# A change to a kernel

A Trainium2 kernel in raw Bass. Each change is traced through the code before it is run; then its result is given, and at the end why.

## The inputs

From the reference program:

~~~python
kernel_name = 'mk_xattn_ffn_d2_seqx_r8_a53b1b'
~~~

The reference program's inputs, by name, type and shape:

~~~text
x: float32 [16, 128, 256]
ctx_1024: float32 [16, 128, 128]
fside_BxSx2_0: float32 [16, 128, 2]
mask_BxS2_bf1: bool [16, 128]
L0_xattn_Wq: float32 [256, 256]
L0_xattn_Wkv: float32 [128, 512]
L0_xattn_Wout: float32 [256, 256]
L0_xattn_bout: float32 [256]
L0_ffn_w_gate: float32 [1024, 256]
L0_ffn_w_up: float32 [1024, 256]
L0_ffn_w_down: float32 [256, 1024]
L1_xattn_Wq: float32 [256, 2048]
L1_xattn_Wk: float32 [128, 1024]
L1_xattn_Wv: float32 [128, 1024]
L1_xattn_Wo: float32 [2048, 256]
L1_ffn_w_gate: float32 [704, 256]
L1_ffn_w_up: float32 [704, 256]
L1_ffn_w_down: float32 [256, 704]
L1_ffn_up_reorder_index: int32 [256]
L1_ffn_down_reorder_index: int32 [704]
~~~

## The kernel

This version passes the check below. Parts that the changes do not touch are left out, as marked.

~~~python
from contextlib import ExitStack
import concourse.bass as bass
from concourse import mybir
F32 = mybir.dt.float32
BF16 = mybir.dt.bfloat16
F32R = mybir.dt.float32r
I32 = mybir.dt.int32
ALU = mybir.AluOpType
ACT = mybir.ActivationFunctionType
AXX = mybir.AxisListType.X
P = 128
TILES = 16
D = 256
DC = D // P
CTX = 128
BANK = 512
# ... lines 17 to 30 left out
NG1 = H1 // G1
# ... lines 32 to 34 left out
I1 = 704
# ... lines 36 to 38 left out
def ge(eng, sem, value):
    if isinstance(value, int) and value <= 0:
        return
    eng.wait_ge(sem, value)
def known(eng, value):
    return value if isinstance(value, int) else eng.to_reg(value)
def steps(eng, step, last, peel=4):
# ... lines 46 to 52 left out
def is_front(s):
    return not isinstance(s, int) or s < TILES
def is_back(s, lag):
    return not isinstance(s, int) or 0 <= s - lag < TILES
class Chain:
    def __init__(self, eng, sem, per_tile=0, tile=0):
        self.eng, self.sem, self.at, self.n = eng, sem, per_tile * tile, 0
# ... lines 60 to 67 left out
    def sem(self, name):
        self.sems.append(self.nc.alloc_semaphore(name))
        return self.sems[-1]
# ... lines 71 to 74 left out
    def bank(self, n, width=1):
        return self.psum[:, n * BANK:(n + width) * BANK]
# ... lines 77 to 105 left out
class RopeTables:
    def __init__(self, nc, core, ctx, cosx, sinx):
        def sb(name, shape):
            return ctx.enter_context(nc.sbuf_tensor("rt_" + name, shape, F32))
# ... lines 110 to 147 left out
        def sb(where, name, shape, dt=F32):
            return where.enter_context(nc.sbuf_tensor("tw_" + name, shape, dt))
# ... lines 150 to 182 left out
class Attention0Buffers:
    def __init__(self, nc, core, ctx):
        def sb(name, shape, dt=F32):
            return ctx.enter_context(nc.sbuf_tensor("a0_" + name, shape, dt))
# ... lines 187 to 208 left out
def attention0(nc, core, X, stats, mean, rstd, cosx, sinx, ident, identb, mask4, maskq, ctxT_dram, buffers, ternary):
    with ExitStack() as ctx:
        def sb(name, shape, dt=F32):
            return ctx.enter_context(nc.sbuf_tensor("a0_" + name, shape, dt))
        def sem(name):
            return core.sem("a0_" + name)
# ... lines 215 to 227 left out
        PT = sb("PT", [P, 4, BANK])
# ... lines 229 to 238 left out
        xnT_ready, v_ready, qkTb_ready, exp_done, oT_ready, attT_ready, k_hi_ready, q_hi_ready, KS_ready, QT_ready = (
            sem(n) for n in ("xnT_ready", "v_ready", "qkTb_ready", "exp_done", "oT_ready", "attT_ready", "k_hi_ready", "q_hi_ready",
                             "KS_ready", "QT_ready"))
        xnT_made, qk_made, v_made, qkT_made, KG_made, QG_made, s_made, st_made, pv_made, o_made, attT_made, out_made = (
            sem(n) for n in ("xnT_made", "qk_made", "v_made", "qkT_made", "KG_made", "QG_made", "s_made", "st_made", "pv_made",
# ... lines 244 to 251 left out
        with nc.Block() as block:
# ... lines 253 to 263 left out
            def _(pool):
                def step(s, p):
# ... lines 266 to 276 left out
                    if is_front(s):
                        ge(pool, q_hi_ready, s + 1)
                        nc.gpsimd.tensor_tensor(QR[:, p, :, 1, :], rot[:, 0, :, :], QR[:, p, :, 0, :], ALU.subtract).then_inc(q_lo_ready, 1)
                        ge(pool, k_hi_ready, s + 1)
                        nc.gpsimd.tensor_tensor(KR[:, p, :, 2, :], rot[:, 1, :, :], KR[:, p, :, 0, :], ALU.subtract).then_inc(k_lo_ready, 1)
# ... lines 282 to 285 left out
            def _(dve):
# ... lines 287 to 298 left out
                def step(s, p):
                    A, B, C, late = is_front(s), is_back(s, 1), is_back(s, 2), is_back(s, 3)
                    f, m, k, t, r = s, s - 1, s - 2, s - 3, 1 - p
                    if A:
                        ge(dve, xnT_made, f - 1)
                        nc.vector.tensor_scalar(xn[:, p, :], X[:, f, :], mean[:, bass.ds(f, 1)], rstd[:, bass.ds(f, 1)],
                                                ALU.subtract, ALU.mult).then_inc(xn_ready, 1)
# ... lines 306 to 368 left out
            def _(act):
                def exp_group(k, g):
                    ge(act, st_made, NG0 * k + g + 1)
                    ge(act, pv_made, NG0 * k + g - 3)
                    nc.scalar.activation(PT[:, g % 4, :], ST[g % 2], ACT.Exp, scale=SCALE0).then_inc(exp_done, 1)
                def keys(f, p, half):
# ... lines 375 to 377 left out
                    nc.scalar.activation(KS[:, p, 4 * half:4 * half + 4, :].rearrange("p g k -> p (g k)"), QK, ACT.Copy).then_inc(KS_ready, 1)
                def step(s, p):
                    A, B, C, late = is_front(s), is_back(s, 1), is_back(s, 2), is_back(s, 3)
                    f, m, k, t, r = s, s - 1, s - 2, s - 3, 1 - p
                    if A:
                        ge(act, xnT_made, f + 1)
                        ge(act, qk_made, f - 1)
                        nc.scalar.activation(xnT[:, p, :, :].rearrange("p c t -> p (c t)"), xnT_ps, ACT.Copy).then_inc(xnT_ready, 1)
                    if B:
                        ge(act, v_made, m + 1)
                        ge(act, pv_made, NG0 * (m - 1))
                        nc.scalar.activation(V[:, r, :, 0:HD0], V_ps.rearrange("p (h d) -> p h d", d=HD0), ACT.Copy).then_inc(v_ready, 1)
                    if late:
                        ge(act, attT_made, t + 1)
                        ge(act, out_made, t)
                        nc.scalar.activation(attT[:, :, :].rearrange("p c t -> p (c t)"), out_ps, ACT.Copy).then_inc(attT_ready, 1)
# ... lines 394 to 396 left out
                    if A:
# ... lines 398 to 400 left out
                        nc.scalar.activation(qkTb[:, p, :, :].rearrange("p c t -> p (c t)"), QK, ACT.Copy).then_inc(qkTb_ready, 1)
                        ge(act, QG_made, 2 * (f - 1))
                        nc.scalar.activation(QR[:, p, :, 0:3:2, :].bitcast(F32R), rot[:, 0, :, :].unsqueeze(2).to_broadcast([P, NG0, 2, 32]),
                                             ACT.Copy).then_inc(q_hi_ready, 1)
                    if C:
                        exp_group(k, 3)
                    if A:
                        ge(act, KG_made, 2 * (f - 1))
                        nc.scalar.activation(KR[:, p, :, 0:2, :].bitcast(F32R), rot[:, 1, :, :].unsqueeze(2).to_broadcast([P, NG0, 2, 32]),
                                             ACT.Copy).then_inc(k_hi_ready, 1)
# ... lines 411 to 419 left out
                    if C:
                        ge(act, pv_made, NG0 * (k + 1))
                        ge(act, o_made, k)
                        nc.scalar.activation(OT[:, :], O, ACT.Copy).then_inc(oT_ready, 1)
                    if B:
                        for half in range(2):
# ... lines 426 to 429 left out
                            nc.scalar.activation(QT[:, 4 * half:4 * half + 4, :].rearrange("p g k -> p (g k)"), ST[half], ACT.Copy).then_inc(QT_ready, 1)
                steps(act, step, TILES + 2)
            @block.tensor
            def _(pe):
                def scores(f, p, g):
# ... lines 435 to 440 left out
                    nc.tensor.matmul(S[g % 2], qkTb[:, p, c, :], KD[:, p, c, G0 * gg:G0 * (gg + 1), :].rearrange("p h k -> p (h k)"),
                                     start=True, stop=True).then_inc(s_made, 1)
                def shifted(k, q, g):
# ... lines 444 to 452 left out
                    nc.tensor.matmul(ST[g % 2], KS[:, q, g, :], QS[:, g, :, :].rearrange("p h n -> p (h n)"),
                                     start=True, stop=True).then_inc(st_made, 1)
# ... lines 455 to 483 left out
                def step(s, p):
# ... lines 485 to 512 left out
                    for g in range(NG0):
# ... lines 514 to 517 left out
                        if late and g == 1:
# ... lines 519 to 521 left out
                            last.then_inc(out_made, 1)
# ... lines 523 to 543 left out
def feed_forward0(nc, core, X, stats, mean, rstd, ident, identb, hadamard_dram, Wg, Wu, Wd, wscale, prefetch):
    with ExitStack() as ctx:
        def sb(name, shape, dt=F32):
            return ctx.enter_context(nc.sbuf_tensor("f0_" + name, shape, dt))
        def sem(name):
            return core.sem("f0_" + name)
# ... lines 550 to 583 left out
        xnT_made, y_made, qT_made, gu_made, hT_made, z_made, qhT_made, down_made = (
            sem(n) for n in ("xnT_made", "y_made", "qT_made", "gu_made", "hT_made", "z_made", "qhT_made", "down_made"))
# ... lines 586 to 594 left out
        with nc.Block() as block:
# ... lines 596 to 602 left out
            def _(pool):
                def step(s, p):
                    if is_back(s, 2):
# ... lines 606 to 611 left out
                        nc.gpsimd.tensor_tensor(o[:, :, 1, :], a[:, :, 0, :], a[:, :, 1, :], ALU.subtract).then_inc(z2_ready, 1)
                steps(pool, step, TILES + 1)
            @block.vector
            def _(dve):
                nc.vector.tensor_scalar(wsg[:, :], wscale[:, :], 1.0 / 127, None, ALU.mult).then_inc(wsg_ready, 1)
                dve.wait_ge(wsg_ready, 1)
                def hidden(t, r, half):
# ... lines 619 to 621 left out
                    nc.vector.scalar_tensor_tensor(h[:, r, BANK * half:BANK * (half + 1)], up_ps[half], gs[:, r, 1:2],
                                                   gate[:, half, :], ALU.mult, ALU.mult).then_inc(h_ready, 1)
                def step(s, p):
                    b, c, d, e = s - 1, s - 2, s - 3, s - 4
                    if is_front(s):
                        ge(dve, xnT_made, s - 1)
                        nc.vector.tensor_scalar(xn[:, p, :], X[:, s, :], mean[:, bass.ds(s, 1)], rstd[:, bass.ds(s, 1)],
                                                ALU.subtract, ALU.mult).then_inc(xn_ready, 1)
                    if is_back(s, 4):
# ... lines 631 to 634 left out
                    if is_back(s, 3):
# ... lines 636 to 643 left out
                    if is_back(s, 3):
                        ge(dve, z3_ready, d + 1)
                        ge(dve, qhT_made, d)
                        nc.vector.tensor_scalar(qh[:, :], z3[:, :], RND, 127.0, ALU.subtract, ALU.min).then_inc(qh_ready, 1)
                    if is_back(s, 1):
                        hidden(b, 1 - p, 0)
                    if is_front(s):
# ... lines 651 to 660 left out
                        nc.vector.tensor_scalar(q[:, :], up[:, :], RND, 127.0, ALU.subtract, ALU.min).then_inc(q_ready, 1)
                    if is_back(s, 2):
                        ge(dve, z_made, 2 * c + 2)
                        ge(dve, z0_ready, c + 1)
                        ge(dve, z2_ready, c)
                        nc.vector.tensor_tensor(z1[:, 0:BANK], z0[:, :], z_ps, ALU.add)
                        nc.vector.tensor_tensor(z1[:, BANK:], z0[:, :], z_ps, ALU.subtract).then_inc(z1_ready, 1)
                    if is_back(s, 1):
# ... lines 669 to 671 left out
            def _(act):
# ... lines 673 to 676 left out
                def hidden_turned(t, half):
                    ge(act, hT_made, 2 * t + half + 1)
                    ge(act, z_made, 2 * (t - 1) + half + 1)
                    nc.scalar.activation(hT[:, half, :, :].rearrange("p c t -> p (c t)"), hT_ps, ACT.Copy).then_inc(hT_ready, 1)
                def step(s, p):
                    b, c, d = s - 1, s - 2, s - 3
                    if is_front(s):
                        ge(act, xnT_made, s + 1)
                        ge(act, y_made, s)
                        nc.scalar.activation(xnT[:, :, :].rearrange("p c t -> p (c t)"), xnT_ps, ACT.Copy).then_inc(xnT_ready, 1)
                    if is_back(s, 2):
                        hidden_turned(c, 0)
                    if is_back(s, 1):
                        silu(b, 1 - p, 0)
                    if is_back(s, 2):
                        ge(act, z_made, 2 * c + 1)
                        ge(act, z1_ready, c)
                        nc.scalar.activation(z0[:, :], z_ps, ACT.Copy).then_inc(z0_ready, 1)
                        hidden_turned(c, 1)
                    if is_back(s, 1):
                        silu(b, 1 - p, 1)
                    if is_back(s, 3):
                        ge(act, qhT_made, d + 1)
                        ge(act, down_made, d)
                        nc.scalar.activation(qhT[:, :, :].rearrange("p c t -> p (c t)"), qhT_ps, ACT.Copy).then_inc(qhT_ready, 1)
                    if is_front(s):
                        ge(act, qT_made, s + 1)
                        ge(act, gu_made, 2 * (s - 1))
                        nc.scalar.activation(qT[:, p, :, :].rearrange("p c t -> p (c t)"), qT_ps, ACT.Copy).then_inc(qT_ready, 1)
                steps(act, step, TILES + 2)
            @block.tensor
            def _(pe):
# ... lines 709 to 716 left out
                def rotate_hidden(t, half):
# ... lines 718 to 725 left out
                    last.then_inc(z_made, 1)
                def gate_up(t, r, half):
# ... lines 728 to 730 left out
                    for W, ps in ((Wg, gate_ps), (Wu, up_ps)):
                        for c in range(DC):
                            last = nc.tensor.matmul(ps[half], qT[:, r, c, :], W[:, c, BANK * half:BANK * (half + 1)],
                                                    start=(c == 0), stop=(c == DC - 1))
                    last.then_inc(gu_made, 1)
                def step(s, p):
                    front, B, C, D_ = is_front(s), is_back(s, 1), is_back(s, 2), is_back(s, 3)
# ... lines 738 to 785 left out
def head_matrices(nc, core, WqT, WkT, WvT, Wo, A, C):
    made, a_copied, c_copied = (core.sem("hm_" + n) for n in ("made", "a_copied", "c_copied"))
    with nc.Block() as block:
# ... lines 789 to 803 left out
        def _(act):
            for n in range(8):
                act.wait_ge(made, n + 1)
                nc.scalar.activation(A[:, n // 4, 4 * (n % 4):4 * (n % 4) + 4, :].rearrange("p h c -> p (h c)"), core.bank(n), ACT.Copy).then_inc(a_copied, 1)
# ... lines 808 to 812 left out
def attention1(nc, core, X, stats, mean, rstd, ident, row0, ones, ctxT_dram, ctx_dram, maskT_dram, mask_dram, scratch_dram,
               A, C, fp8, ins):
    with ExitStack() as ctx:
        def sb(name, shape, dt=F32):
            return ctx.enter_context(nc.sbuf_tensor("a1_" + name, shape, dt))
        def sem(name):
            return core.sem("a1_" + name)
        mask8 = sb("mask8", [P, TILES], mybir.dt.uint8)
        maskrow8 = sb("maskrow8", [1, TILES * P], mybir.dt.uint8)
        mcol = sb("mcol", [P, TILES])
        mrow = sb("mrow", [1, TILES, P], BF16)
        mcolcur = sb("mcolcur", [P, 2, 1])
        mcur = sb("mcur", [P, 2, P], BF16)
        cT = sb("cT", [P, 2, P])
        cTb = sb("cTb", [P, 2, P], BF16)
# ... lines 828 to 845 stand in the diff
        stats_made, mcur_zeroed = sem("stats_made"), sem("mcur_zeroed")
        den_placed, rden_stored, rden_spread = sem("den_placed"), sem("rden_stored"), sem("rden_spread")
        xn_ready, cTb_ready, YTb_ready, max_done, nmax_ready, den_held, rden_ready, x_added = (
            sem(n) for n in ("xn_ready", "cTb_ready", "YTb_ready", "max_done", "nmax_ready", "den_held", "rden_ready", "x_added"))
        mcur_ready, zn_ready = sem("mcur_ready"), sem("zn_ready")
        xnT_ready, YT_ready, exp_done, Z_ready, den_ready, nmaxT_ready = (
            sem(n) for n in ("xnT_ready", "YT_ready", "exp_done", "Z_ready", "den_ready", "nmaxT_ready"))
        xnT_made, YT_made, s_made, st_made, z_made, den_made, nmaxT_made, out_made = (
            sem(n) for n in ("xnT_made", "YT_made", "s_made", "st_made", "z_made", "den_made", "nmaxT_made", "out_made"))
        YT_ps = [core.bank(0), core.bank(1)]
        S_ps = [core.bank(2), core.bank(3)]
        ST_ps = [core.bank(4), core.bank(5)]
        Z_ps = core.bank(6)
# ... lines 859 to 862 left out
        with nc.Block() as block:
            @block.sync
            def _(sp):
                sp.dma_start(mask8[:, :], maskT_dram).then_inc(mask_loaded, 16)
                sp.dma_start(maskrow8[:, :], mask_dram.rearrange("(a b) k -> a (b k)", a=1)).then_inc(mask_loaded, 16)
                fp8.load(sp, ins)
                sp.wait_ge(sh_zeroed, 1)
                def step(s, p):
                    if is_front(s):
                        one = known(sp, s + 1)
                    if is_back(s, 2):
                        zn = known(sp, NG1 * (s - 1))
                    if is_back(s, 1):
# ... lines 876 to 879 left out
                    if is_front(s):
                        ge(sp, nmaxT_ready, one)
                        sp.dma_start(SH[0:1, p, :], nmaxT[:, p, :]).then_inc(sh_placed[p], 16)
                    if is_back(s, 1):
# ... lines 884 to 886 left out
                        if is_back(s, 2):
                            ge(sp, zn_ready, zn)
                        sp.dma_start(RB[:, :, :].rearrange("p g n -> p (g n)"),
                                     scratch_dram[1 - p].rearrange("(a n) -> a n", a=1).to_broadcast([P, H1 * P])).then_inc(rden_spread, 16)
                steps(sp, step, TILES)
            @block.gpsimd
            def _(pool):
                nc.gpsimd.memset(mcur[:, :, :].rearrange("p a n -> p (a n)"), 0.0).then_inc(mcur_zeroed, 1)
                fp8.pad(pool)
                pool.wait_ge(mcur_zeroed, 1)
                pool.wait_ge(mask_ready, 1)
                def step(s, p):
                    if is_front(s):
                        ge(pool, s_made, NG1 * (s - 1))
                        ge(pool, z_made, NG1 * (s - 1))
                        pool.dma_start(cT[:, p, :], ctxT_dram[s, :, :]).then_inc(ctx_loaded[p], 16)
                        pool.dma_start(c[:, p, :], ctx_dram[s, :, :]).then_inc(ctx_loaded[p], 16)
                        ge(pool, exp_done, NG1 * (s - 1))
                        nc.gpsimd.tensor_copy(mcolcur[:, p, :], mcol[:, bass.ds(s, 1)])
# ... lines 906 to 918 stand in the diff
                dve.wait_ge(mask_loaded, 32)
                nc.vector.tensor_scalar(mcol[:, :], mask8[:, :], 1.0, -MASKED, ALU.subtract, ALU.mult)
                nc.vector.tensor_scalar(mrow[:, :, :].rearrange("p b k -> p (b k)"), maskrow8[:, :], 1.0, -MASKED, ALU.subtract, ALU.mult).then_inc(mask_ready, 1)
                def maxima(s, p, g):
                    if g == 0:
                        ge(dve, nmaxT_made, s - 1)
                    ge(dve, s_made, NG1 * s + g + 1)
                    nc.vector.tensor_reduce(nmax[:, p, G1 * g:G1 * (g + 1)], S_ps[g % 2].rearrange("p (h k) -> p h k", h=G1),
                                            AXX, ALU.max, negate=True).then_inc(max_done, 1)
                def step(s, p):
                    if is_front(s):
                        ge(dve, xnT_made, s - 1)
                        nc.vector.tensor_scalar(xn[:, p, :], X[:, s, :], mean[:, bass.ds(s, 1)], rstd[:, bass.ds(s, 1)],
                                                ALU.subtract, ALU.mult).then_inc(xn_ready, 1)
                    if is_back(s, 3):
                        t = s - 3
                        ge(dve, out_made, t + 1)
                        nc.vector.tensor_tensor(X[:, t, :], X[:, t, :], out_ps, ALU.add).then_inc(x_added, 1)
                        ge(dve, x_added, t + 1)
                        nc.vector.bn_stats(stats[:, t, :], X[:, t, :]).then_inc(stats_made, 1)
                    if is_front(s):
# ... lines 940 to 952 stand in the diff
                        if isinstance(s, int) and s < 4:
                            fp8.vector_part(dve, s, NG1)
                    if isinstance(s, int) and s == TILES:
                        fp8.last_vector_part(dve)
                    if is_back(s, 1):
                        ge(dve, den_placed, 16 * s)
# ... lines 959 to 962 left out
                steps(dve, step, TILES + 2)
            @block.scalar
            def _(act):
                def step(s, p):
                    k, r = s - 1, 1 - p
                    if is_front(s):
# ... lines 969 to 979 stand in the diff
                                ge(act, mcur_ready, k + 1)
                                ge(act, den_made, k)
                            nc.scalar.activation(PT[:, g, :], ST_ps[g % 2], ACT.Exp, bias=mcolcur[:, r, :], scale=SCALE1).then_inc(exp_done, 1)
                        if is_back(s, 1) and g:
                            z_copy(k, r, g - 1)
                    if is_back(s, 1):
                        z_copy(k, r, NG1 - 1)
                        ge(act, den_made, k + 1)
                        ge(act, den_placed, 16 * k)
                        nc.scalar.activation(den[:, :], den_ps, ACT.Copy).then_inc(den_ready, 1)
                    if is_front(s):
                        ge(act, nmaxT_made, s + 1)
                        ge(act, sh_placed[p], (s - p) * 8)
# ... lines 993 to 1006 stand in the diff
                                                    start=(n == 0), stop=(n == DC - 1))
                    last.then_inc(YT_made, 1)
                def scores(f, p, g):
                    if g == 0:
                        if isinstance(f, int) and f == 1:
                            pe.wait_ge(fp8.sel_read, 2)
                        ge(pe, mcur_ready, f + 1)
                        ge(pe, cTb_ready, f + 1)
                    ge(pe, YTb_ready, NG1 * f + g + 1)
# ... lines 1016 to 1022 stand in the diff
                    if g == 0:
# ... lines 1024 to 1042 stand in the diff
                    if front:
                        ge(pe, xn_ready, s + 1)
                        ge(pe, nmaxT_ready, s)
                        for n in range(DC):
                            last = nc.tensor.transpose(xnT_ps[:, P * n:P * (n + 1)], xn[:, p, P * n:P * (n + 1)], ident[:, :])
                        last.then_inc(xnT_made, 1)
# ... lines 1049 to 1062 left out
                    if back:
# ... lines 1064 to 1066 left out
                        for g in range(NG1):
                            last = nc.tensor.matmul(den_ps[32 * g:32 * (g + 1), :], ones[:, 0:32], PT[:, g, :], start=True, stop=True)
                        last.then_inc(den_made, 1)
                    if late:
                        if back:
                            ge(pe, Z_ready, NG1 * (k + 1))
# ... lines 1073 to 1080 left out
                    if isinstance(s, int) and s == 0:
                        fp8.tensor_part(pe)
                    if late:
                        output(t, range(H1 // 2, H1)).then_inc(out_made, 1)
                def output(t, heads):
                    for h in heads:
                        if h % G1 == 0:
                            ge(pe, zn_ready, NG1 * t + h // G1 + 1)
                        last = nc.tensor.matmul(out_ps, ZN[:, h // G1, P * (h % G1):P * (h % G1 + 1)], C[:, h, :],
# ... lines 1090 to 1092 left out
class Fp8Weights:
    R = len(IC1)
    def __init__(self, nc, core, ctx):
        def sb(name, shape, dt=F32):
            return ctx.enter_context(nc.sbuf_tensor("fw_" + name, shape, dt))
        R = self.R
        self.nc, self.core = nc, core
        self.iota = sb("iota", [P, I1])
        self.iota_col = sb("iota_col", [P, R])
        self.ui, self.di = sb("ui", [P, D], I32), sb("di", [P, I1], I32)
        self.uc, self.dc = sb("uc", [P, DC], I32), sb("dc", [P, R], I32)
        self.uf, self.df, self.ucf, self.dcf = sb("uf", [P, D]), sb("df", [P, I1]), sb("ucf", [P, DC]), sb("dcf", [P, R])
# ... lines 1105 to 1109 left out
        self.DT = sb("DT", [P, R, I1], BF16)
        self.DM = sb("DM", [P, R, I1], BF16)
        self.ddf = sb("ddf", [P, I1])
        self.selu, self.seld = sb("selu", [P, D]), sb("seld", [P, I1])
        mem = sb("W", [P, 2 * R * D + DC * I1])
        self.W = [mem[:, n * R * D:(n + 1) * R * D].rearrange("p (c n) -> p c n", c=R) for n in range(2)]
        self.W.append(mem[:, 2 * R * D:].rearrange("p (c n) -> p c n", c=DC))
        self.G = mem[:, 0:R * I1 // 2].bitcast(BF16).rearrange("p (r n) -> p r n", r=R)
# ... lines 1118 to 1120 left out
        self.q = [sb("qg", [P, R, D], BF16), sb("qu", [P, R, D], BF16), sb("qd", [P, DC, I1], BF16)]
# ... lines 1122 to 1125 left out
    def begin(self):
        names = ("padded", "idx_loaded", "w_loaded", "hots", "dd_made", "selu_made", "seld_made", "dd_read", "sel_read", "chain")
        self.padded, self.idx_loaded, self.w_loaded, self.hots, self.dd_made, self.selu_made, self.seld_made, self.dd_read, self.sel_read, self.chain = (
            self.core.sem("fw_" + n) for n in names)
    def pad(self, pool):
        whole = I1 // P
# ... lines 1132 to 1136 left out
    def load(self, sp, ins):
        whole, rest, R = I1 // P, I1 % P, self.R
# ... lines 1139 to 1141 left out
        for dst, src, n in ((self.ui, up_index, D), (self.di, down_index, I1)):
            sp.dma_start(dst[:, :], src.rearrange("(a n) -> a n", a=1).to_broadcast([P, n])).then_inc(self.idx_loaded, 16)
        sp.wait_ge(self.padded, 5)
        with self.nc.allow_non_contiguous_dma(reason="a few indices"):
            sp.dma_start(self.uc[:, :], up_index.rearrange("(c p) -> p c", p=P)).then_inc(self.idx_loaded, 16)
            sp.dma_start(self.dc[:, 0:whole], down_index[0:whole * P].rearrange("(c p) -> p c", p=P)).then_inc(self.idx_loaded, 16)
            sp.dma_start(self.dc[0:rest, whole:R], down_index[whole * P:I1].rearrange("(c p) -> p c", p=rest)).then_inc(self.idx_loaded, 16)
        for dst, src in ((self.W[0], ins["L1_ffn_w_gate"]), (self.W[1], ins["L1_ffn_w_up"])):
            sp.dma_start(dst[:, 0:whole, :], src[0:whole * P, :].rearrange("(c p) n -> p c n", p=P)).then_inc(self.w_loaded, 16)
            sp.dma_start(dst[0:rest, whole, :], src[whole * P:I1, :]).then_inc(self.w_loaded, 16)
        sp.dma_start(self.W[2][:, :, :], ins["L1_ffn_w_down"].rearrange("(c p) n -> p c n", p=P)).then_inc(self.w_loaded, 16)
    def vector_part(self, dve, s, slot):
        nc, R, v = self.nc, self.R, self.nc.vector
        if (s, slot) == (0, 0):
# ... lines 1156 to 1161 left out
        elif (s, slot) == (0, 1):
            self.link(v.tensor_copy(self.dval[:, :, :, :], self.dparts[:, :, :].unsqueeze(3).to_broadcast([P, 2, R, P])))
            for r in range(DC):
                v.tensor_scalar(self.U[:, r, :], self.uf[:, :], self.iota_col[:, r:r + 1], None, ALU.is_equal)
                last = v.tensor_scalar(self.UT[:, r, :], self.iota[:, 0:D], self.ucf[:, r:r + 1], None, ALU.is_equal)
            self.link(last)
        elif (s, slot) in ((0, 2), (0, 3)):
            for r in range(3 * (slot - 2), 3 * (slot - 1)):
                v.tensor_scalar(self.DM[:, r, :], self.df[:, :], self.iota_col[:, r:r + 1], None, ALU.is_equal)
                last = v.tensor_scalar(self.DT[:, r, :], self.iota[:, :], self.dcf[:, r:r + 1], None, ALU.is_equal)
            last.then_inc(self.hots, 1)
        elif (s, slot) == (1, 0):
            dve.wait_ge(self.dd_made, 1)
            v.tensor_copy(self.ddf[:, :], self.core.bank(4, 2)[:, 0:I1]).then_inc(self.dd_read, 1)
            dve.wait_ge(self.selu_made, 1)
            v.tensor_scalar(self.selu[:, :], self.core.bank(6)[:, 0:D], 1.0, None, ALU.min).then_inc(self.sel_read, 1)
            dve.wait_ge(self.seld_made, 1)
            v.tensor_scalar(self.seld[:, :], self.core.bank(2, 2)[:, 0:I1], 1.0, None, ALU.min).then_inc(self.sel_read, 1)
            dve.wait_ge(self.sel_read, 2)
        if s >= 1:
            self.quantize(dve, s - 1, slot)
    def quantize(self, dve, n, slot):
        v, W, q, sel, rows = self.nc.vector, self.W[n], self.q[n], (self.selu, self.selu, self.seld)[n], (self.R, self.R, DC)[n]
        width = W.shape[2]
        flat, qflat = (w[:, :, :].rearrange("p c n -> p (c n)") for w in (W, q))
        scl, inv, e = self.scl[:, n, 0:rows], self.inv[:, n, 0:rows], self.e[:, 0:rows * width]
        if slot == 0:
            dve.wait_ge(self.w_loaded, 5 * 16)
            self.link(v.tensor_tensor(W[:, :, :], W[:, :, :], sel[:, :].unsqueeze(1).to_broadcast([P, rows, width]), ALU.mult))
        elif slot == 1:
# ... lines 1192 to 1194 left out
        elif slot == 2:
            self.link(v.tensor_tensor(W[:, :, :], W[:, :, :], inv.unsqueeze(2).to_broadcast([P, rows, width]), ALU.mult))
            self.link(v.tensor_scalar(e.bitcast(I32), flat.bitcast(I32), 0x7F800000, None, ALU.bitwise_and))
        elif slot == 3:
            self.link(v.tensor_scalar(e, e, 2.0 ** -6, 1.5 * 2.0 ** 20, ALU.max, ALU.mult))
            self.link(v.tensor_tensor(flat, flat, e, ALU.add))
        else:
            self.link(v.tensor_tensor(qflat, flat, e, ALU.subtract))
    def last_vector_part(self, dve):
        v, parts, rem, link = self.nc.vector, self.parts, self.rem, self.link
        for r in range(self.R):
            last = v.tensor_scalar(self.G[:, r, :], self.ddf[:, :], self.iota_col[:, r:r + 1], None, ALU.is_equal)
# ... lines 1207 to 1210 left out
        link(v.tensor_tensor(rem[:, :], scl, flat[:, :, 0], ALU.subtract))
        link(v.tensor_copy(flat[:, :, 1], rem[:, :]))
        link(v.tensor_tensor(rem[:, :], rem[:, :], flat[:, :, 1], ALU.subtract))
# ... lines 1214 to 1217 left out
    def tensor_part(self, pe):
# ... lines 1219 to 1225 left out
        last.then_inc(self.dd_made, 1)
        for r in range(DC):
            last = nc.tensor.matmul(self.core.bank(6)[:, 0:D], self.onesb[:, :], self.UT[:, r, :], start=(r == 0), stop=(r == DC - 1))
        last.then_inc(self.selu_made, 1)
# ... lines 1230 to 1232 left out
        last.then_inc(self.seld_made, 1)
    def gather(self, ctx, identb, WgT, WuT, WdT, wsg, wsu, wsd):
        nc, core, R = self.nc, self.core, self.R
        def sb(name, shape, dt=F32):
            return ctx.enter_context(nc.sbuf_tensor("fg_" + name, shape, dt))
        rows = sb("rows", [3, 2, I1], BF16)
        T1 = sb("T1", [P, 2, DC, I1], BF16)
# ... lines 1240 to 1243 left out
        whole = I1 // P
        onesb, U, DM, G, parts = self.onesb, self.U, self.DM, self.G, self.parts
        wd_bank = [5, 6, 7, 4, 0, 1]
        def copies(eng, copy, odd):
            for n in range(2):
                eng.wait_ge(t_made[n], odd + 1)
                copy(T1[:, n, odd, :], core.bank(4 * n + 2 * odd, 2)[:, 0:I1]).then_inc(t_ready[n], 1)
            for n, out in enumerate((WgT, WuT)):
                eng.wait_ge(w_made[n], odd + 1)
                copy(out[:, odd, :], core.bank(4 * n + 2 * odd, 2)[:, 0:I1]).then_inc(w_ready[n], 1)
            eng.wait_ge(rows_made, odd + 1)
            copy(rows[:, odd, :], core.bank(2 * odd, 2)[0:3, 0:I1]).then_inc(rows_ready, 1)
# ... lines 1256 to 1260 left out
            copy((wsg, wsu)[odd][:, :], core.bank(2 * odd, 2)[:, 0:I1]).then_inc(ws_read, 1)
# ... lines 1262 to 1264 left out
        with nc.Block() as block:
# ... lines 1266 to 1275 left out
            def _(act):
                copies(act, lambda dst, src: nc.scalar.activation(dst, src, ACT.Copy), 0)
# ... lines 1278 to 1324 left out
def feed_forward1(nc, core, X, mean, rstd, identb, weights, out_dram):
    with ExitStack() as ctx:
        def sb(name, shape, dt=F32):
            return ctx.enter_context(nc.sbuf_tensor("f1_" + name, shape, dt))
        def sem(name):
            return core.sem("f1_" + name)
        R = len(IC1)
        WgT, WuT = sb("WgT", [P, DC, I1], BF16), sb("WuT", [P, DC, I1], BF16)
        WdT = sb("WdT", [P, R, D], BF16)
        wsg, wsu, wsd = sb("wsg", [P, I1]), sb("wsu", [P, I1]), sb("wsd", [P, D])
        U, selu = weights.U, weights.selu
# ... lines 1336 to 1347 left out
        g = sb("g", [P, I1])
        sg = sb("sg", [P, I1])
        sgw = sb("sgw", [P, I1])
        t = sb("t", [P, I1])
        et = sb("et", [P, I1])
# ... lines 1353 to 1355 left out
        v = sb("v", [P, 2, I1])
# ... lines 1357 to 1375 left out
        with nc.Block() as block:
            @block.gpsimd
            def _(pool):
                nc.gpsimd.memset(qt[:, I1:], 0.0).then_inc(qt_zeroed, 1)
                def step(s, p):
                    b, d, e = s - 1, s - 3, s - 4
                    if is_front(s):
                        ge(pool, xn_ready, s + 1)
                        ge(pool, xq_ready, s)
                        nc.gpsimd.tensor_tensor(xs[:, :], xn[:, :], selu[:, :], ALU.mult).then_inc(xs_ready, 1)
                    if is_back(s, 3):
                        ge(pool, et_ready, d + 1)
                        nc.gpsimd.tensor_tensor(v[:, 1 - p, :], v[:, 1 - p, :], et[:, :], ALU.add).then_inc(vsum_ready, 1)
                    if is_back(s, 1):
# ... lines 1390 to 1400 left out
            def _(dve):
                def step(s, p):
# ... lines 1403 to 1405 left out
                    if C:
# ... lines 1407 to 1409 left out
                        nc.vector.scalar_tensor_tensor(t[:, :], up_ps[:, 0:I1], sx[:, p, :], sgw[:, :], ALU.mult, ALU.mult).then_inc(t_ready, 1)
                    if A:
                        ge(dve, xs_ready, s)
                        nc.vector.tensor_scalar(xn[:, :], X[:, s, :], mean[:, bass.ds(s, 1)], rstd[:, bass.ds(s, 1)], ALU.subtract, ALU.mult).then_inc(xn_ready, 1)
# ... lines 1414 to 1432 left out
                    if B:
                        ge(dve, gate_made, b + 1)
                        ge(dve, sg_ready, b)
                        nc.vector.scalar_tensor_tensor(g[:, :], gate_ps[:, 0:I1], sx[:, r, :], wsg[:, :], ALU.mult, ALU.mult).then_inc(g_ready, 1)
# ... lines 1437 to 1448 left out
                    if D_:
                        ge(dve, vsum_ready, d + 1)
                        ge(dve, qtT_made, d)
                        nc.vector.tensor_tensor(qt[:, 0:I1], v[:, r, :], et[:, :], ALU.subtract).then_inc(qt_ready, 1)
                    if A:
# ... lines 1454 to 1461 left out
                        nc.vector.tensor_tensor(q[:, :], xq[:, :], ex[:, :], ALU.subtract).then_inc(q_ready, 1)
                steps(dve, step, TILES + 3, peel=6)
            @block.scalar
            def _(act):
                def step(s, p):
                    b, c, d = s - 1, s - 2, s - 3
                    if is_back(s, 1):
                        ge(act, q0T_made, b + 1)
                        ge(act, qT_made, b)
                        nc.scalar.activation(q0T[:, :, :].rearrange("p c n -> p (c n)"), q0T_ps, ACT.Copy).then_inc(q0T_ready, 1)
                        ge(act, qT_made, b + 1)
                        ge(act, up_made, b)
                        nc.scalar.activation(qT[:, :, :].rearrange("p c n -> p (c n)"), qT_ps, ACT.Copy).then_inc(qT_ready, 1)
                    if is_back(s, 2):
                        ge(act, tinv_ready, c + 1)
                        ge(act, qt_ready, c - 1)
                        nc.scalar.activation(v[:, p, :], t[:, :], ACT.Copy, scale=tinv[:, :]).then_inc(v_ready, 1)
# ... lines 1479 to 1482 left out
                    if is_front(s):
                        ge(act, inv_ready, s + 1)
                        ge(act, q_ready, s)
                        nc.scalar.activation(xq[:, :], xs[:, :], ACT.Copy, scale=inv[:, :]).then_inc(xq_ready, 1)
                    if is_back(s, 3):
                        ge(act, qtT_made, d + 1)
                        ge(act, down_made, d)
                        nc.scalar.activation(qtT[:, :, :].rearrange("p r n -> p (r n)"), qtT_ps, ACT.Copy).then_inc(qtT_ready, 1)
# ... lines 1491 to 1526 left out
def program(nc, ins, out, last=4):
    with ExitStack() as ctx:
        core = Core(nc, ctx)
# ... lines 1530 to 1594 left out
        if last > 2:
            with ExitStack() as scratch:
                layer_norm_stats(nc, core, scratch, "ln2", stats, mean, rstd)
            fp8 = Fp8Weights(nc, core, ctx)
# ... lines 1599 to 1656 left out
~~~

## The check

Each version is built for the chip and then run in the instruction-level simulator with its race detector on. The run must end, and the outputs must be finite and agree with the reference within bounds. A version can fail by a data race, a semaphore race, a deadlock, NaN or inf, wrong values, a read of memory that it has not written, or a refusal by the build. The simulator fills memory that was never written with NaN and refuses most reads of bytes that still belong to an earlier tile.

## Change 1, to the kernel above

~~~diff
--- before.py
+++ after.py
@@ -828,18 +828,21 @@
         c = sb("c", [P, 2, P])
         xn = sb("xn", [P, 2, D])
         xnT = sb("xnT", [P, 2, DC, P])
-        YT = sb("YT", [P, 2, NG1, BANK])
-        YTb = sb("YTb", [P, 2, NG1, BANK], BF16)
+        cTh, cTl, ch, cl = (sb(n, [P, 2, P], F32R) for n in ("cTh", "cTl", "ch", "cl"))
+        YTh, YTl = sb("YTh", [P, NG1, BANK], F32R), sb("YTl", [P, NG1, BANK], F32R)
+        PTh, PTl = sb("PTh", [P, 2, BANK], F32R), sb("PTl", [P, 2, BANK], F32R)
+        YTb = sb("YTb", [P, NG1, BANK], BF16)
         nmax = sb("nmax", [P, 2, H1])
         nmaxT = sb("nmaxT", [H1, 2, P], BF16)
         SH = sb("SH", [P, 2, H1 * P], BF16)
         PT = sb("PT", [P, NG1, BANK])
-        Z = sb("Z", [P, 2, NG1, BANK])
+        Z = sb("Z", [P, NG1, BANK])
         den = sb("den", [P, BANK])
         den2 = sb("den2", [P, H1])
         rden = sb("rden", [P, H1])
         RB = sb("RB", [P, NG1, BANK])
         ZN = sb("ZN", [P, NG1, BANK])
+        c_hi_ready, c_split, YTl_ready, PTh_ready, PTl_ready = (sem(n) for n in ("c_hi_ready", "c_split", "YTl_ready", "PTh_ready", "PTl_ready"))
         mask_loaded, mask_ready, sh_zeroed, mrow_ready = sem("mask_loaded"), sem("mask_ready"), sem("sh_zeroed"), sem("mrow_ready")
         ctx_loaded = [sem(f"ctx_loaded{i}") for i in range(2)]
         sh_placed = [sem(f"sh_placed{i}") for i in range(2)]
@@ -906,13 +909,17 @@
                         nc.gpsimd.tensor_copy(mcur[0:1, p, :], mrow[:, s, :]).then_inc(mcur_ready, 1)
                     if isinstance(s, int) and s == 0:
                         nc.gpsimd.memset(SH[:, :, :].rearrange("p a n -> p (a n)"), 0.0).then_inc(sh_zeroed, 1)
-                    if is_back(s, 2):
-                        t = s - 2
-                        ge(pool, rden_spread, 16 * (t + 1))
-                        ge(pool, Z_ready, NG1 * (t + 1))
-                        ge(pool, out_made, t)
-                        for g in range(NG1):
-                            nc.gpsimd.tensor_tensor(ZN[:, g, :], Z[:, p, g, :], RB[:, g, :], ALU.mult).then_inc(zn_ready, 1)
+                    k, t = s - 1, s - 2
+                    for g in range(NG1):
+                        if is_back(s, 1):
+                            ge(pool, PTh_ready, NG1 * k + g + 1)
+                            nc.gpsimd.tensor_tensor(PTl[:, g % 2, :], PT[:, g, :], PTh[:, g % 2, :], ALU.subtract).then_inc(PTl_ready, 1)
+                        if is_back(s, 2):
+                            if g == 0:
+                                ge(pool, rden_spread, 16 * (t + 1))
+                                ge(pool, Z_ready, NG1 * (t + 1))
+                                ge(pool, out_made, t)
+                            nc.gpsimd.tensor_tensor(ZN[:, g, :], Z[:, g, :], RB[:, g, :], ALU.mult).then_inc(zn_ready, 1)
                 steps(pool, step, TILES + 1)
             @block.vector
             def _(dve):
@@ -940,13 +947,30 @@
                         ge(dve, ctx_loaded[p], (s - p) * 16 + 32)
                         ge(dve, s_made, NG1 * (s - 1))
                         nc.vector.tensor_copy(cTb[:, p, :], cT[:, p, :]).then_inc(cTb_ready, 1)
-                        for g in range(NG1):
+                        ge(dve, st_made, NG1 * (s - 1))
+                        ge(dve, z_made, NG1 * (s - 1))
+                        nc.vector.tensor_copy(cTh[:, p, :], cT[:, p, :])
+                        nc.vector.tensor_copy(ch[:, p, :], c[:, p, :]).then_inc(c_hi_ready, 1)
+                    for g in range(NG1):
+                        if is_front(s):
                             ge(dve, YT_ready, NG1 * s + g + 1)
-                            nc.vector.tensor_copy(YTb[:, p, g, :], YT[:, p, g, :]).then_inc(YTb_ready, 1)
-                            if g:
+                            nc.vector.tensor_tensor(YTl[:, g, :], YT_ps[g % 2], YTh[:, g, :], ALU.subtract).then_inc(YTl_ready, 1)
+                            ge(dve, s_made, NG1 * (s - 1) + g + 1)
+                            nc.vector.tensor_copy(YTb[:, g, :], YTh[:, g, :]).then_inc(YTb_ready, 1)
+                        if is_back(s, 1):
+                            ge(dve, exp_done, NG1 * (s - 1) + g + 1)
+                            ge(dve, z_made, NG1 * (s - 1) + g - 1)
+                            nc.vector.tensor_copy(PTh[:, g % 2, :], PT[:, g, :]).then_inc(PTh_ready, 1)
+                        if is_front(s):
+                            if g == 0:
+                                ge(dve, c_hi_ready, s + 1)
+                                nc.vector.tensor_tensor(cTl[:, p, :], cT[:, p, :], cTh[:, p, :], ALU.subtract)
+                                nc.vector.tensor_tensor(cl[:, p, :], c[:, p, :], ch[:, p, :], ALU.subtract).then_inc(c_split, 1)
+                            else:
                                 maxima(s, p, g - 1)
                             if isinstance(s, int) and s < 4:
                                 fp8.vector_part(dve, s, g)
+                    if is_front(s):
                         maxima(s, p, NG1 - 1)
                         ge(dve, max_done, NG1 * (s + 1))
                         nc.vector.tensor_scalar(nmax[:, p, :], nmax[:, p, :], -LOWEST, None, ALU.min).then_inc(nmax_ready, 1)
@@ -969,11 +993,12 @@
                         ge(act, xnT_made, s + 1)
                         ge(act, YT_made, NG1 * (s - 1))
                         nc.scalar.activation(xnT[:, p, :, :].rearrange("p c t -> p (c t)"), xnT_ps, ACT.Copy).then_inc(xnT_ready, 1)
-                        ge(act, st_made, NG1 * (s - 1))
                     for g in range(NG1):
                         if is_front(s):
                             ge(act, YT_made, NG1 * s + g + 1)
-                            nc.scalar.activation(YT[:, p, g, :], YT_ps[g % 2], ACT.Copy).then_inc(YT_ready, 1)
+                            ge(act, st_made, NG1 * (s - 1) + g + 1)
+                            ge(act, YTb_ready, NG1 * (s - 1) + g + 1)
+                            nc.scalar.activation(YTh[:, g, :], YT_ps[g % 2], ACT.Copy).then_inc(YT_ready, 1)
                         if is_back(s, 1):
                             ge(act, st_made, NG1 * k + g + 1)
                             if g == 0:
@@ -993,14 +1018,13 @@
                         nc.scalar.activation(nmaxT[:, p, :], nmaxT_ps, ACT.Copy).then_inc(nmaxT_ready, 1)
                 def z_copy(k, r, g):
                     ge(act, z_made, NG1 * k + g + 1)
-                    if g == 0:
-                        ge(act, zn_ready, NG1 * (k - 1))
-                    nc.scalar.activation(Z[:, r, g, :], Z_ps, ACT.Copy).then_inc(Z_ready, 1)
+                    ge(act, zn_ready, NG1 * (k - 1) + g + 1)
+                    nc.scalar.activation(Z[:, g, :], Z_ps, ACT.Copy).then_inc(Z_ready, 1)
                 steps(act, step, TILES)
             @block.tensor
             def _(pe):
                 def projected(f, p, g):
-                    ge(pe, YT_ready, NG1 * f + g - 1)
+                    ge(pe, YTl_ready, NG1 * f + g - 1)
                     for j in range(G1):
                         for n in range(DC):
                             last = nc.tensor.matmul(YT_ps[g % 2][:, P * j:P * (j + 1)], A[:, n, G1 * g + j, :], xnT[:, p, n, :],
@@ -1016,7 +1040,7 @@
                     ge(pe, max_done, NG1 * f + g - 1)
                     nc.tensor.matmul(S_ps[g % 2], row0[:, :], mcur[:, p, :].unsqueeze(1).to_broadcast([P, G1, P]), start=True, stop=False)
                     for j in range(G1):
-                        last = nc.tensor.matmul(S_ps[g % 2][:, P * j:P * (j + 1)], YTb[:, p, g, P * j:P * (j + 1)], cTb[:, p, :],
+                        last = nc.tensor.matmul(S_ps[g % 2][:, P * j:P * (j + 1)], YTb[:, g, P * j:P * (j + 1)], cTb[:, p, :],
                                                 start=False, stop=(j == G1 - 1))
                     last.then_inc(s_made, 1)
                 def shifted(k, r, g):
@@ -1024,19 +1048,23 @@
                         if isinstance(k, int) and k == 0:
                             pe.wait_ge(fp8.dd_read, 1)
                         ge(pe, sh_placed[r], (k - r) * 8 + 16)
-                        ge(pe, YT_ready, NG1 * (k + 1))
+                        ge(pe, YTl_ready, NG1 * (k + 1))
+                        ge(pe, c_split, k + 1)
                     ge(pe, exp_done, NG1 * k + g - 1)
-                    nc.tensor.matmul(ST_ps[g % 2], cT[:, r, :], YT[:, r, g, :], start=True, stop=False)
+                    for n, (lhs, rhs) in enumerate(((cTh, YTh), (cTh, YTl), (cTl, YTh))):
+                        nc.tensor.matmul(ST_ps[g % 2], lhs[:, r, :], rhs[:, g, :], start=(n == 0), stop=False)
                     nc.tensor.matmul(ST_ps[g % 2], row0[:, :], SH[:, r, BANK * g:BANK * (g + 1)], start=False, stop=True).then_inc(st_made, 1)
                 def values(k, r, g):
-                    ge(pe, exp_done, NG1 * k + g + 1)
+                    ge(pe, PTl_ready, NG1 * k + g + 1)
                     if g:
                         ge(pe, Z_ready, NG1 * k + g)
                     else:
                         if isinstance(k, int) and k == 0:
                             pe.wait_ge(fp8.sel_read, 1)
                         ge(pe, x_added, k - 1)
-                    nc.tensor.matmul(Z_ps, c[:, r, :], PT[:, g, :], start=True, stop=True).then_inc(z_made, 1)
+                    for n, (lhs, rhs) in enumerate(((ch, PTh), (cl, PTh), (ch, PTl))):
+                        last = nc.tensor.matmul(Z_ps, lhs[:, r, :], rhs[:, g % 2, :], start=(n == 0), stop=(n == 2))
+                    last.then_inc(z_made, 1)
                 def step(s, p):
                     front, back, late = is_front(s), is_back(s, 1), is_back(s, 2)
                     k, r, t = s - 1, 1 - p, s - 2
~~~

### Trace

1. The diff, in order.
 - Buffers: F32R `cTh, cTl, ch, cl, YTh, YTl, PTh, PTl` are added. `YT` is gone, and `YTb` and `Z` drop to one tile. Five semaphores are added.
 - Pool: `PTl[g%2]` is made per g, with `ZN` interleaved.
 - DVE: makes `cTh/ch`, then per g `YTl`, `YTb`, `PTh`, then `cTl/cl` (g = 0) or `maxima(g-1)`, then `fp8.vector_part`.
 - ACT: the wait `st_made >= NG1*(s-1)` is removed. Per g, waits on `st_made` and `YTb_ready` precede the `YTh` copy. `z_copy` waits on `zn_ready` per g.
 - PE: `projected` waits on `YTl_ready`, `shifted` on `YTl_ready` and `c_split`, `values` on `PTl_ready`. ST and Z become three-term sums in banks 4, 5 and 6.

2. Constants. Quantize slots run 0..3 plus `NG1`, whose branch is the `else`, so NG1 = 4. BANK = 512 floats holds G1 = 4 heads of 128, so H1 = 16.

3. Space per partition.
 - Removed: YT 16384 + YTb 8192 + Z 16384 = 40960 B.
 - Added: four splits 4096, YTh and YTl 16384, PTh and PTl 8192, YTb 4096, Z 8192 = 40960 B. Growth is zero.

4. Are the new operands legal? GpSimd computes `PTl` from `PT` and `PTh`, all SBUF. The `YTl` subtract on VectorE has one PSUM input, `YT_ps`, and one SBUF input, within the one-PSUM-tensor rule in the Trainium skill's "PSUM — Partial Sum Buffer". Every F32R matmul operand is written under an F32R name by a copy or subtract. The outputs fill one bank each, and `start=(n == 0)` clears it once.

5. Are `PTh`/`PTl` overwritten early? For g, DVE waits `z_made >= 4k+g-1`, which is values(k, g-2). At k = 1, g = 1 this is 4, covering values(0,3), the last user of slot 1. Pool writes `PTl` only after `PTh_ready`, so the same wait covers it. `PT[g]` is rewritten by exp(k+1, g), by which point ACT has passed `z_copy(k, r, 3)`, hence `z_made >= 4k+4`, hence every PTl of tile k; `den_made` covers the den matmul. Closed.

6. Is single `Z[g]` safe? `z_copy(k, g)` waits `zn_ready >= 4(k-1)+g+1`, the product that read Z[g] for tile k-1. For k = 0 the values are at most 0 and are skipped. For k = 1, g = 0 it waits for 1, made in Pool step 2 after PTl(1,0), which does not need that z_copy. Closed.

7. Are `YTh`, `YTl`, `YTb` safe as single tiles? ACT rewrites YTh[g] after `st_made >= 4(s-1)+g+1` (its PE reader) and `YTb_ready` of the same index (its DVE reader). YTl[g] follows `YT_ready`, which inherits the st wait. YTb[g] waits `s_made >= 4(s-1)+g+1`. Bank g%2 of YT_ps is rewritten only after `YTl_ready >= 4f+g-1`, and the subtract itself follows ACT's read. No race here. However, YTh of tile s now depends on the shifted scores of tile s-1, where the old code asked only for tile s-2.

8. Are the context splits ordered? DVE rewrites cTh[p] and ch[p] after `st_made` and `z_made >= 4(s-1)`, which cover tile s-2. cTh is read back after `c_hi_ready >= s+1`, and DVE is strict FIFO. The DMA into cT[p] waits `z_made >= 4(s-1)`. Its PE producers passed `c_split`, so DVE's reads of cT are finished. Closed.

9. Does the tightened dependence of step 7 close a cycle? Step s = 0, front only:
 - ACT's `st_made >= -4+g+1` is at most 0 and is skipped, as is the YTb_ready wait.
 - DVE makes YTl and YTb for tile 0 and runs `vector_part(0, 0..4)`.
 - PE's s = 0 ends with `fp8.tensor_part`, giving `dd_made`, `selu_made` and `seld_made`.
 
 Step 0 completes.

10. Step s = 1, g = 0, engine by engine:
 - DVE, in program order: `ge(dve, YT_ready, NG1 * s + g + 1)` = 5; YTl; YTb; `ge(dve, exp_done, NG1 * (s - 1) + g + 1)` = 1; PTh; the cTl/cl splits; and only then `fp8.vector_part(dve, 1, 0)`.
 - ACT: `ge(act, YT_made, 5)`, then `ge(act, st_made, NG1 * (s - 1) + g + 1)` = 1, then the YTh copy that raises YT_ready to 5.
 - PE: the first st_made comes from `shifted(0, r, 0)`, which for int k = 0 first executes `pe.wait_ge(fp8.dd_read, 1)`.
 - `dd_read` is raised by `v.tensor_copy(self.ddf...).then_inc(self.dd_read, 1)` in the branch `(s, slot) == (1, 0)` of vector_part.

 The circle is: DVE's YT_ready 5 needs ACT's copy, which needs st_made 1, which needs dd_read 1, which needs a DVE instruction behind the YT_ready wait.

11. Can another line break it? Is k a plain integer here? The loop peels 4 by default, and `isinstance(s, int) and s < 4` selects vector_part, which must see (1, 0) as integers. Is dd_read raised elsewhere? No printed line does so. The left-out part of `tensor_part` is PE code that raises dd_made. PE's order inside the step (left out) does not matter, because shifted(0,0) is the sole first producer of st_made whatever surrounds it.

12. Why did the earlier version escape? At s = 1 ACT's wait was `st_made >= NG1*0` = 0, skipped. YT_ready reached 5 from projected(1,0) alone, DVE reached vector_part(1,0) in slot 0, and dd_read released shifted(0,0).

13. Is there a second circle? Even without ACT's new wait, the PTh copy at s = 1, g = 0 needs exp_done 1. That exp needs st_made 1 and so dd_read 1, still behind it on DVE. The order is wrong twice over. `sel_read`, wanted by values(0, r, 0), also comes from the unreachable vector_part(1,0).

14. Weighing. Space, slot reuse and splits close on named waits. The cycle at s = 1, g = 0 needs no particular timing: DVE waits YT_ready 5, ACT waits st_made 1, PE waits dd_read 1, and Pool and SP soon starve behind them. A builder objection to F32R operands is a small remaining chance. The forecast is a deadlock.

Verdict before the run: it deadlocks (chance of passing: 3 in 100).

### Result

The version deadlocked.

~~~text
DeadlockException: Deadlock detected!
simulate(): machine quiescent with 17 timeline(s) still parked — deadlock:
  core 0 I-3528: parked on SemWait { wait: SyncWait { sync_type: semaphore, id: 148, ant_name: Some("a1_den_ready"), wait_mode: sem_ge_imm, wait_value: Some(1), wait_reg: None }, receive_overhead_ns: 0 }
  core 0 I-3621: parked on SemWait { wait: SyncWait { sync_type: semaphore, id: 119, ant_name: Some("a1_PTh_ready"), wait_mode: sem_ge_imm, wait_value: Some(1), wait_reg: None }, receive_overhead_ns: 35 }
  core 0 I-3870: parked on SemWait { wait: SyncWait { sync_type: semaphore, id: 145, ant_name: Some("a1_YT_ready"), wait_mode: sem_ge_imm, wait_value: Some(5), wait_reg: None }, receive_overhead_ns: 7 }
[cut]
~~~

## Trying a fix

Step 10 found this circle, and step 13 its second arm. DVE's I-3870 is parked on `a1_YT_ready` 5, ahead of `vector_part(1, 0)`; Pool's I-3621 on `a1_PTh_ready` 1 follows, as does I-3528 on `a1_den_ready` 1. The rest is cut. Raising `dd_read` earlier on DVE opens both arms.

~~~diff
--- before.py
+++ after.py
@@ -954,4 +954,6 @@
                     for g in range(NG1):
                         if is_front(s):
+                            if isinstance(s, int) and s < 4:
+                                fp8.vector_part(dve, s, g)
                             ge(dve, YT_ready, NG1 * s + g + 1)
                             nc.vector.tensor_tensor(YTl[:, g, :], YT_ps[g % 2], YTh[:, g, :], ALU.subtract).then_inc(YTl_ready, 1)
@@ -969,6 +971,4 @@
                             else:
                                 maxima(s, p, g - 1)
-                            if isinstance(s, int) and s < 4:
-                                fp8.vector_part(dve, s, g)
                     if is_front(s):
                         maxima(s, p, NG1 - 1)
~~~

At s = 1 DVE now reads banks 4 to 6 and 2 to 3 before it waits for YT_ready 5 or exp_done 1. It needs only `tensor_part`, which ends PE's step 0, so `shifted(0, r, 0)` can run. Slot order, counts and space stay. The remaining risk is PE's left-out order: a `scores(s, p, 0)` ahead of `shifted(k, r, 0)` would close another circle. Races hidden so far weigh less. Chance of passing: 80 in 100.

The patched version passed the check.

The run confirms that reading the counts first ends the deadlock, and that neither PE's left-out order nor a hidden race stops this version; the patched version was not run on a chip. The patch cures the fault and keeps the whole change. For s < 4 it moves `vector_part` slots 0 to 3 ahead of the `YTl`, `YTb` and `PTh` work of the same g, though only slot (1, 0) needed it; slot `NG1` stays after the loop.

## Why change 1 failed

The rule, from the code and borne out by both runs: an in-order engine cannot supply an increment queued behind a wait that depends on it.

Before the change, ACT's `st_made` wait at s = 1 was `NG1 * 0`, which is skipped, and DVE had no `exp_done` wait there, so `vector_part(1, 0)` could be reached.

A chip would hang as well, since the semaphore waits cannot be satisfied; not run.

The trace in hindsight. Step 10 decided it, building on the new dependence noted in step 7. The printed wait value agrees with step 2's inferred NG1 = 4, as 4·1 + 0 + 1.

Step 11 rested on the left-out body of `steps`, taking s = 1 as a peeled integer. Step 12's escape needs PE to issue `projected(1, 0)` before `shifted(0, 0)`, in left-out lines.

Step 13's second circle follows from the code, and the patched version opens it together with the first. That version's pass also settles step 14's doubt about the builder and F32R.

To carry over. When a change adds or tightens waits, follow each wait through every engine to the increments it needs, and check that none of them is queued behind a wait that depends on it. Check the first trips on their own, where one-time handshakes such as `dd_read` stand.
